# A change to a kernel

A Trainium2 kernel in raw Bass. Each change is traced through the code before it is run; then its result is given, and at the end why.

## The inputs

The reference program's inputs, by name, type and shape:

~~~text
L0_attn_a_X: float32 [8, 256, 128]
L0_attn_a_Wq: float32 [128, 256]
L0_attn_a_Wk: float32 [128, 256]
L0_attn_a_Wv: float32 [128, 256]
L0_attn_a_Wo: float32 [256, 128]
L0_attn_a_lambda_q1: float32 [16, 8]
L0_attn_a_lambda_k1: float32 [16, 8]
L0_attn_a_lambda_q2: float32 [16, 8]
L0_attn_a_lambda_k2: float32 [16, 8]
L0_attn_a_rms_scale: float32 [16]
L0_attn_b_Wq: float32 [128, 128]
L0_attn_b_Wk: float32 [128, 128]
L0_attn_b_Wv: float32 [128, 128]
L0_attn_b_Wo: float32 [128, 128]
L0_ffn_fc1_A: float32 [32, 128, 64]
L0_ffn_fc1_B: float32 [32, 64, 512]
L0_ffn_fc2_A: float32 [32, 512, 64]
L0_ffn_fc2_B: float32 [32, 64, 128]
L0_ffn_fc1_logits: float32 [32]
L0_ffn_fc2_logits: float32 [32]
~~~

## The kernel

This version passes the check below. Parts that the changes do not touch are left out, as marked.

~~~python
from contextlib import ExitStack
import numpy as np
import concourse.bass as bass
from concourse import mybir
F32 = mybir.dt.float32
BF16 = mybir.dt.bfloat16
I32 = mybir.dt.int32
ALU = mybir.AluOpType
ACT = mybir.ActivationFunctionType
AX = mybir.AxisListType.X
P = 128
SEQS, SEQ, D = 8, 256, 128
TILES = SEQS * SEQ // P
FIRST = 1
TPS = SEQ // P
HEADS, DH = 16, 8
DV = 2 * DH
MAPS = 2 * HEADS
F = 512
FCH = F // P
PRIMS, R = 32, 64
KR = PRIMS * R // P
LN_EPS = 1e-5
RMS_EPS = 1e-5
LIN_EPS = 1e-12
LAMBDA_INIT = 0.8
SCALE = float(1.0 / np.sqrt(DH))
NEG = -1e30
Q_PART = (0, 0, 1, 1, 0, 2)
K_PART = (0, 1, 0, 1, 2, 0)
TERMS = len(Q_PART)
SHIFT_ROWS = 2
SROWS = 96
XROWS = P
GMAPS = 16
GROUPS = SEQS * MAPS // GMAPS
UMAPS = 4
UNITS = SEQS * MAPS // UMAPS
UPG = GMAPS // UMAPS
UPS = MAPS // UMAPS
SLOTS = 16
BANKS_U = 3
PROBS = 4
L_SHIFT, L_EXP, L_PV, L_OT, L_VAUG = 4, 6, 8, 9, 5
L_DEN, L_DIFF, L_SQ, L_MS, L_NORM, L_OPT, L_OPROJ, L_STAT = 16, 17, 18, 19, 21, 22, 23, 23
ROOT_SEED = 0x5F3759DF
ROOT_STEPS, ROOT_FIRST = 11, 2
POINTS = 4
def live(index, count):
    return not isinstance(index, int) or 0 <= index < count
def past(value):
    return not isinstance(value, int) or value > 0
def repeat(eng, turns, turn):
    turn(0)
    with eng.Fori(1, turns) as it:
        turn(it)
def hybrid_kernel(nc, X, Wq, Wk, Wv, Wo, lq1, lk1, lq2, lk2, rms_scale, bWq, bWk, bWv, bWo,
# ... lines 58 to 60 left out
    parts_dram = nc.dram_tensor("qk_parts", (SEQS, 12, P, SEQ), BF16, kind="Internal").ap()
    with ExitStack() as ctx:
        def sb(name, shape, dt=F32):
            return ctx.enter_context(nc.sbuf_tensor(name, shape, dt))
        def sem(name):
            return ctx.enter_context(nc.semaphore(name))
        ps = ctx.enter_context(nc.psum_tensor("ps", [P, 8, 512], F32))
        xs = sb("xs", [P, TILES, D])
        moments = sb("moments", [P, TILES, 2])
        stats = sb("stats", [P, TILES, 6])
        shift_ln = sb("shift_ln", [P, TILES])
        moments_new = sb("moments_new", [P, 8, 2])
        rstd = sb("rstd", [P, TILES])
        std = sb("std", [P, TILES])
        eps = sb("eps", [P, 1])
        ident = sb("ident", [P, P])
        ident_bf = sb("ident_bf", [P, P], BF16)
        future_bf = sb("future_bf", [P, UMAPS, P], BF16)
        upto = sb("upto", [P, P])
# ... lines 80 to 103 left out
        qk_parts = sb("qk_parts_sb", [P, 2, 12, SEQ], BF16)
        qk_rest = sb("qk_rest", [P, 2, 2, 512])
# ... lines 106 to 109 left out
        def carve(at, shape, dt=F32, parts=P):
            n = int(np.prod(shape))
            words = n if dt == F32 else n // 2
            ap = arena[0:parts, at:at + words]
            if dt != F32:
                ap = ap.bitcast(dt)
            names = "abcdef"[:len(shape)]
            if len(shape) > 1:
                ap = ap.rearrange(f"p ({' '.join(names)}) -> p {' '.join(names)}",
                                  **{k: s for k, s in zip(names[1:], shape[1:])})
            return ap, at + words
        a1, at = carve(0, (PRIMS * R,))
        b1, at = carve(at, (KR, F))
        a2, at = carve(at, (FCH, PRIMS * R))
        b2, at = carve(at, (KR, D))
        stack23, at = carve(0, (2, 2, GMAPS, SEQ), BF16)
        vaug, at = carve(at, (2, TPS, HEADS, DV + 1))
        probs, at = carve(at, (PROBS, BANKS_U, 512))
        ot_sb, at = carve(at, (2, SEQ))
        o_sb, at = carve(at, (2, TPS, MAPS, DV + 1))
        rowmax, at = carve(at, (2, TPS, GMAPS))
        shift, at = carve(at, (2, SHIFT_ROWS, SEQ), BF16, GMAPS)
        rden, at = carve(at, (TPS, MAPS))
        rden2, at = carve(at, (TPS, HEADS))
        o1, at = carve(at, (TPS, HEADS, DV))
        o2, at = carve(at, (TPS, HEADS, DV))
        o_n, at = carve(at, (TPS, HEADS, DV))
        msum, at = carve(at, (TPS * HEADS,))
        mrms, at = carve(at, (TPS * HEADS,))
        root_half, at = carve(at, (TPS * HEADS,))
        root_tmp, at = carve(at, (TPS * HEADS,))
        oT, at = carve(at, (TPS, 2, P))
        def q_stack(slot):
            return stack01[:, slot, 0] if slot < 2 else stack23[:, slot - 2, 0]
        def k_stack(slot):
            return stack01[:, slot, 1] if slot < 2 else stack23[:, slot - 2, 1]
# ... lines 146 to 154 left out
        tick_pool, tick_dve = sem("tick_pool"), sem("tick_dve")
        small_in = sem("small_in")
        rms_in = sem("rms_in")
        factors_in = [sem(f"factors_in{i}") for i in range(4)]
        consts = sem("consts")
        eps_done = sem("eps_done")
        stats_done = sem("stats_done")
# ... lines 162 to 168 left out
        high_done = sem("high_done")
        rest_done = sem("rest_done")
        mid_done = sem("mid_done")
        low_done = sem("low_done")
# ... lines 173 to 196 left out
        def carry_wait(eng, tick):
            eng.sem_inc(tick, 1)
# ... lines 199 to 213 left out
        FGROUPS = 4 + KR
        with nc.Block() as block:
            @block.sync
            def _(sp):
                sp.dma_start(xs[:, 0:4, :], x_tiles[:, 0:4, :]).then_inc(x_in[0], 16)
                for i, w in enumerate((Wq, Wk, Wv)):
                    sp.dma_start(wqkv[:, i, :], w).then_inc(w_in, 16)
                for i in range(1, 4):
                    sp.dma_start(xs[:, 4 * i:4 * i + 4, :], x_tiles[:, 4 * i:4 * i + 4, :]).then_inc(x_in[i], 16)
                for i, w in enumerate((bWq, bWk, bWv, bWo)):
                    sp.dma_start(wb_raw[:, i, :], w).then_inc(small_in, 16)
                sp.dma_start(wo_raw[:, :, :], Wo.rearrange("(c p) n -> p c n", p=P)).then_inc(small_in, 16)
                for i, w in enumerate((lq1, lk1, lq2, lk2)):
                    sp.dma_start(lam_in[:, i, :],
                                 w.rearrange("h d -> (h d)").partition_broadcast(P)).then_inc(small_in, 16)
                for i, w in enumerate((fc1_logits, fc2_logits)):
                    sp.dma_start(logits[:, i, :], w.partition_broadcast(P)).then_inc(small_in, 16)
                for i in range(P // DV):
                    sp.dma_start(rms_col[DV * i:DV * (i + 1), :],
                                 rms_scale.rearrange("(p a) -> p a", a=1)).then_inc(rms_in, 16)
                sp.dma_start(a1, fc1_A.rearrange("k d r -> d k r")).then_inc(factors_in[0], 16)
                def load_fc1_b(half):
                    c = KR // 2 * half
                    sp.dma_start(b1[:, c:c + KR // 2], fc1_B.rearrange("k r f -> (k r) f")
                                 .rearrange("(c p) f -> p c f", p=P)[:, c:c + KR // 2]).then_inc(factors_in[1], 16)
                def load_fc2_a(chunk):
                    sp.dma_start(a2[:, chunk, :], fc2_A[:, chunk * P:(chunk + 1) * P, :].rearrange("k f r -> f k r"))\
                      .then_inc(factors_in[2], 16)
                for it in range(SEQS // 2):
                    for u in range(2):
                        sp.wait_ge(low_done, 2 * (2 * it + u) + 2)
                        sp.dma_start(parts_dram[2 * it + u].rearrange("c p t -> p c t"),
                                     qk_parts[:, u]).then_inc(parts_out[u], 16)
                    if it < 2:
                        load_fc1_b(it)
                    if it > 0:
                        load_fc2_a(it - 1)
                load_fc2_a(FCH - 1)
                sp.dma_start(b2, fc2_B.rearrange("k r f -> (k r) f").rearrange("(c p) f -> p c f", p=P))\
                  .then_inc(factors_in[3], 16)
                for u in range(2):
                    sp.wait_ge(parts_out[u], 16 * SEQS // 2)
                sp.wait_ge(consts, 11)
                for g in range(2):
                    load_stack(sp, g, g)
            @block.gpsimd
            def _(pool):
                nc.gpsimd.memset(eps[:], LN_EPS).then_inc(eps_done, 1)
                nc.gpsimd.memset(ident[:], 0.0)
                nc.gpsimd.memset(upto[:], 1.0)
                nc.gpsimd.memset(ones[:], 1.0)
                nc.gpsimd.memset(future_bf[:], 0.0).then_inc(consts, 1)
                pool.wait_ge(consts, 1)
                nc.gpsimd.affine_select(out=ident[:], in_=ident[:], compare_op=ALU.not_equal, fill=1.0,
                                        base=0, pattern=[[-1, P]], channel_multiplier=1).then_inc(consts, 1)
                nc.gpsimd.affine_select(out=upto[:], in_=upto[:], compare_op=ALU.is_ge, fill=0.0,
                                        base=0, pattern=[[1, P]], channel_multiplier=-1).then_inc(consts, 1)
                nc.gpsimd.affine_select(out=future_bf[:], in_=future_bf[:], compare_op=ALU.is_ge, fill=NEG,
                                        base=0, pattern=[[0, UMAPS], [-1, P]],
                                        channel_multiplier=1).then_inc(consts, 1)
                pool.wait_ge(consts, 2)
                nc.gpsimd.tensor_copy(ident_bf[:], ident[:]).then_inc(consts, 1)
                nc.gpsimd.memset(values[:, :, :, DV], 1.0)
                for slot in range(2):
                    fill_stacks(pool, slot, consts, 5 + 3 * slot)
                def turn(it):
                    for u in range(2):
                        for side in range(2):
                            pool.wait_ge(mid_done, 2 * (2 * it + u) + side + 1)
                            nc.gpsimd.tensor_tensor(
                                qk_parts[:, u, 8 + 2 * side:10 + 2 * side, :].rearrange("p c t -> p (c t)"),
                                qk_rest[:, u, side, :],
                                qk_parts[:, u, 4 + 2 * side:6 + 2 * side, :].rearrange("p c t -> p (c t)"),
                                op=ALU.subtract).then_inc(low_done, 1)
                repeat(pool, SEQS // 2, turn)
            @block.scalar
            def _(act):
                act.wait_ge(eps_done, 1)
                for i in range(4):
                    c = slice(4 * i, 4 * i + 4)
                    act.wait_ge(moments_done, 4 * i + 4)
                    nc.scalar.activation(std[:, c], moments[:, c, 1], ACT.Sqrt, bias=eps[:, 0:1]).then_inc(std_done, 1)
                def turn(it):
                    for u in range(2):
                        b = 2 * it + u
                        act.wait_ge(xT_done, b + 1)
                        nc.scalar.copy(xnT1[:, u, :], ps[:, 4 * u, 0:SEQ]).then_inc(xnT_done, 1)
                    for u in range(2):
                        b = 2 * it + u
                        if past(it):
                            act.wait_ge(parts_out[u], 16 * it)
                        for side in range(2):
                            act.wait_ge(proj_done, 3 * b + side + 1)
                            nc.scalar.copy(
                                qk_parts[:, u, 2 * side:2 * side + 2, :].rearrange("p c t -> p (c t)"),
                                ps[:, 4 * u + 1 + side, :]).then_inc(high_done, 1)
                        act.wait_ge(proj_done, 3 * b + 3)
                        for t in range(TPS):
                            last = nc.scalar.copy(values[:, TPS * b + t, :, 0:DV],
                                                  ps[:, 4 * u + 3, t * 256:(t + 1) * 256]
                                                  .rearrange("p (h d) -> p h d", h=HEADS))
                        last.then_inc(v_done, 1)
                repeat(act, SEQS // 2, turn)
                for i in range(2):
                    act.wait_ge(s_lg, 2)
                    nc.scalar.activation(lg_exp[:, i, :], logits[:, i, :], ACT.Exp, bias=lg_negmax[:, i:i + 1],
                                         accum_out=lg_sum[:, i:i + 1]).then_inc(s_lge, 1)
                act.wait_ge(s_lam, 2)
                nc.scalar.activation(lam_exp[:], lam_sum[:], ACT.Exp).then_inc(s_lame, 1)
                act.wait_ge(wbT_ps, 1)
                nc.scalar.copy(wbT[:].rearrange("p a b -> p (a b)"), ps[:, 4, :]).then_inc(wbT_done, 1)
                act.wait_ge(s_mix, 7)
                for i in range(5, FGROUPS, 2):
                    act.wait_ge(fT_ps, i + 1)
                    if i >= 8:
                        act.wait_ge(acc_done, i - 3)
                    nc.scalar.activation(a2T[:, (i - 4) % 4, :], ps[:, i % 2, :], ACT.Copy,
                                         scale=mix_col[:, 1, i - 4:i - 3]).then_inc(fT_done_act, 1)
                act.wait_ge(acc_done, FGROUPS)
                nc.scalar.copy(w2[:].rearrange("p a b -> p (a b)"), ps[:, 3, :]).then_inc(w12_done, 1)
            @block.vector
            def _(dve):
                for t in range(TILES):
                    if t % 4 == 0:
                        dve.wait_ge(x_in[t // 4], 16)
                    nc.vector.bn_stats(stats[:, t, :], xs[:, t, :]).then_inc(stats_done, 1)
                    if t % 4 == 3:
                        for j in range(t - 3, t + 1):
                            dve.wait_ge(stats_done, t + 1)
                            nc.vector.bn_aggr(moments[:, j, :], stats[:, j, :]).then_inc(moments_done, 1)
                for i in range(4):
                    c = slice(4 * i, 4 * i + 4)
                    dve.wait_ge(std_done, i + 1)
                    nc.vector.reciprocal(rstd[:, c], std[:, c]).then_inc(rstd_done, 1)
                def turn(it):
                    dve.wait_ge(rstd_done, it + 1)
                    if past(it):
                        dve.wait_ge(xT_done, 2 * it)
                    for u in range(2):
                        for t in range(TPS):
                            tile = 2 * (2 * it + u) + t
                            last = nc.vector.tensor_scalar(xn1[:, u, t, :], xs[:, tile, :],
                                                           moments[:, tile, 0:1], rstd[:, bass.ds(tile, 1)],
                                                           op0=ALU.subtract, op1=ALU.mult)
                        last.then_inc(xn_done, 1)
                    for u in range(2):
                        b = 2 * it + u
                        for side in range(2):
                            dve.wait_ge(high_done, 2 * b + side + 1)
                            if past(it):
                                dve.wait_ge(low_done, 4 * it)
                            nc.vector.tensor_tensor(
                                qk_rest[:, u, side, :], ps[:, 4 * u + 1 + side, :],
                                qk_parts[:, u, 2 * side:2 * side + 2, :].rearrange("p c t -> p (c t)"),
                                op=ALU.subtract).then_inc(rest_done, 1)
                        for side in range(2):
                            dve.wait_ge(rest_done, 2 * b + side + 1)
                            nc.vector.tensor_copy(
                                qk_parts[:, u, 4 + 2 * side:6 + 2 * side, :].rearrange("p c t -> p (c t)"),
                                qk_rest[:, u, side, :]).then_inc(mid_done, 1)
                repeat(dve, SEQS // 2, turn)
                dve.wait_ge(small_in, 16 * 11)
                for i in range(2):
                    nc.vector.tensor_reduce(out=lg_negmax[:, i:i + 1], in_=logits[:, i, :], axis=AX, op=ALU.max,
                                            negate=True).then_inc(s_lg, 1)
                for i in range(2):
                    nc.vector.tensor_tensor(lam_prod[:, i, :], lam_in[:, 2 * i, :], lam_in[:, 2 * i + 1, :],
                                            op=ALU.mult).then_inc(s_mix, 1)
                for i in range(2):
                    dve.wait_ge(s_mix, i + 1)
# ... lines 384 to 386 left out
                dve.wait_ge(s_lge, 2)
                nc.vector.reciprocal(lg_inv[:], lg_sum[:]).then_inc(s_mix, 1)
                dve.wait_ge(s_mix, 3)
                for i in range(2):
# ... lines 391 to 421 left out
            def _(pe):
                pe.wait_ge(consts, 5)
                pe.wait_ge(w_in, 16 * 3)
                def turn(it):
                    for u in range(2):
                        b = 2 * it + u
                        pe.wait_ge(xn_done, b + 1)
                        if past(it):
                            pe.wait_ge(xnT_done, 2 * it)
                        for t in range(TPS):
                            last = nc.tensor.transpose(ps[:, 4 * u, t * P:(t + 1) * P], xn1[:, u, t, :], ident[:])
                        last.then_inc(xT_done, 1)
                    for u in range(2):
                        b = 2 * it + u
                        pe.wait_ge(xnT_done, b + 1)
                        if past(it):
                            pe.wait_ge(rest_done, 4 * it)
                        for side in range(2):
                            for c in range(2):
                                last = nc.tensor.matmul(ps[:, 4 * u + 1 + side, c * SEQ:(c + 1) * SEQ],
                                                        wqkv[:, side, c * P:(c + 1) * P], xnT1[:, u, :],
                                                        start=True, stop=True)
                            last.then_inc(proj_done, 1)
                        if past(it):
                            pe.wait_ge(v_done, 2 * it)
                        for t in range(TPS):
                            last = nc.tensor.matmul(ps[:, 4 * u + 3, t * 256:(t + 1) * 256],
                                                    xnT1[:, u, t * P:(t + 1) * P], wqkv[:, 2, :],
                                                    start=True, stop=True)
                        last.then_inc(proj_done, 1)
# ... lines 452 to 458 left out
                def factor_transposes(i):
                    if i >= 2:
                        if i - 2 < 4 or i % 2 == 0:
                            pe.wait_ge(fT_done, min(i - 1, 4) + max(0, (i - 2 - 4) // 2 + 1))
                        else:
                            pe.wait_ge(fT_done_act, (i - 2 - 5) // 2 + 1)
                    for j in range(4):
                        if i < 4:
                            c = 4 * i + j
                            src = a1[:, c * P:(c + 1) * P]
                        else:
                            src = a2[:, j, (i - 4) * P:(i - 3) * P]
                        last = nc.tensor.transpose(ps[:, i % 2, j * P:(j + 1) * P], src, ident[:])
                    last.then_inc(fT_ps, 1)
                def factor_products(i):
                    if i < 4 or i % 2 == 0:
                        pe.wait_ge(fT_done, min(i + 1, 4) + max(0, (i - 4) // 2 + 1))
                    else:
                        pe.wait_ge(fT_done_act, (i - 5) // 2 + 1)
                    for j in range(4):
                        if i < 4:
                            c = 4 * i + j
                            last = nc.tensor.matmul(ps[:, 2, :], a1T[:, c, :], b1[:, c, :],
                                                    start=(c == 0), stop=(c == KR - 1))
                        else:
                            c = i - 4
                            last = nc.tensor.matmul(ps[:, 3, j * P:(j + 1) * P], a2T[:, c % 4, j * P:(j + 1) * P],
                                                    b2[:, c, :], start=(c == 0 and j == 0),
                                                    stop=(c == KR - 1), skip_group_check=True)
                    last.then_inc(acc_done, 1)
                for i in range(FGROUPS + 2):
                    if i == 0:
                        pe.wait_ge(factors_in[0], 16)
                    if i == 2:
                        pe.wait_ge(factors_in[1], 16 * 2)
                    if i == 4:
                        pe.wait_ge(factors_in[2], 16 * FCH)
                    if i == 6:
                        pe.wait_ge(factors_in[3], 16)
                    if i < FGROUPS:
                        factor_transposes(i)
                    if i >= 2:
# ... lines 501 to 510 left out
        scoredT = sem("scoredT")
# ... lines 512 to 530 left out
        S_BANK, T_BANK, O_BANK, OT_BANK, M_BANK = 0, 2, 4, 6, 7
        TAIL = UPS + 1
        TAIL_OUT = L_OPT - UPS
# ... lines 534 to 542 left out
        def unit(it, j, lag):
            return SLOTS * it + j - lag
        def group(it, j, lag):
            return (SLOTS // UPG) * it + (j - lag) // UPG
        def seq(it, j, lag):
            return (SLOTS // UPS) * it + (j - lag) // UPS
        def oprojs_before(it, j):
            return (SLOTS // UPS) * it + (j - L_OPROJ - 1) // UPS + 1
        def shifts_before(it, j):
            return (SLOTS // UPG) * it + (j - L_SHIFT - 1) // UPG + 1
# ... lines 553 to 555 left out
            def store_shift(g, slot):
                sp.wait_ge(shift_lo, g + 1)
                for part in range(SHIFT_ROWS):
                    sp.dma_start(q_stack(slot)[SROWS + part:SROWS + part + 1], shift[:, slot % 2, part, :])\
                      .then_inc(shift_in[slot], 16)
# ... lines 561 to 892 left out
        BT = 4
        PAIR = 2
        PT = PAIR * BT
        at = 0
        hT, at = carve(at, (PAIR, FCH, BT * P))
        f_xn, at = carve(at, (PAIR, BT, D))
        f_xnT, at = carve(at, (PAIR, BT * P))
        feed_end = at
        def feed_sems(tag):
            return {k: sem(f"{tag}_{k}") for k in "std rstd xn xT xnT up gelu down res st mom stored".split()}
        F1, F2 = feed_sems("f1"), feed_sems("f2")
        def half_std(act, half, done):
            c = slice(PT * half, PT * half + PT)
            nc.scalar.activation(std[:, c], moments[:, c, 1], ACT.Sqrt, bias=eps[:, 0:1]).then_inc(done, 1)
        def half_rstd(dve, half, std_sem, done):
            c = slice(PT * half, PT * half + PT)
            dve.wait_ge(std_sem, half + 1)
            nc.vector.reciprocal(rstd[:, c], std[:, c]).then_inc(done, 1)
            dve.wait_ge(done, half + 1)
        def half_shift(dve, half, done):
            c = slice(PT * half, PT * half + PT)
            nc.vector.scalar_tensor_tensor(out=shift_ln[:, c], in0=moments[:, c, 0], scalar=-1.0, in1=rstd[:, c],
                                           op0=ALU.mult, op1=ALU.mult).then_inc(done, 1)
        def feed_norm_scalar(act, S, turn):
            half_std(act, turn, S["std"])
            for u in range(PAIR):
                act.wait_ge(S["xT"], PAIR * turn + u + 1)
                nc.scalar.copy(f_xnT[:, u, :], ps[:, u, :]).then_inc(S["xnT"], 1)
        def feed_gelu_scalar(act, S, turn):
            for u in range(PAIR):
                k = PAIR * turn + u
                if turn > 0:
                    act.wait_ge(S["down"], k - 1)
                for c in range(FCH):
                    act.wait_ge(S["up"], FCH * k + c + 1)
                    nc.scalar.activation(hT[:, u, c, :], ps[:, 2 + c, :], ACT.Gelu_apprx_tanh)\
                        .then_inc(S["gelu"], 1)
        def feed_norm_vector(dve, S, turn):
            half_rstd(dve, turn, S["std"], S["rstd"])
            if turn > 0:
                dve.wait_ge(S["xT"], PAIR * turn)
            for u in range(PAIR):
                for t in range(BT):
                    tile = BT * (PAIR * turn + u) + t
                    last = nc.vector.tensor_scalar(f_xn[:, u, t, :], xs[:, tile, :], moments[:, tile, 0:1],
                                                   rstd[:, tile:tile + 1], op0=ALU.subtract, op1=ALU.mult)
                last.then_inc(S["xn"], 1)
        def feed_residual_vector(dve, S, turn):
            for u in range(PAIR):
                k = PAIR * turn + u
                x4 = xs[:, BT * k:BT * k + BT, :].rearrange("p t d -> p (t d)")
                dve.wait_ge(S["down"], k + 1)
                nc.vector.tensor_tensor(x4, ps[:, 6 + u, :], x4, op=ALU.add).then_inc(S["res"], 1)
                if S is F1:
                    dve.wait_ge(S["res"], k + 1)
                    token_moments(dve, tick_dve, BT * k, BT, S["st"], S["mom"], k, at=TPS)
        def feed_norm_tensor(pe, S, turn):
            for u in range(PAIR):
                pe.wait_ge(S["xn"], PAIR * turn + u + 1)
                if turn > 0:
                    pe.wait_ge(S["xnT"], PAIR * (turn - 1) + u + 1)
                for t in range(BT):
                    last = nc.tensor.transpose(ps[:, u, t * P:(t + 1) * P], f_xn[:, u, t, :], ident[:])
                last.then_inc(S["xT"], 1)
        def feed_up_tensor(pe, S, turn):
            for u in range(PAIR):
                k = PAIR * turn + u
                pe.wait_ge(S["xnT"], k + 1)
                for c in range(FCH):
                    if k > 0:
                        pe.wait_ge(S["gelu"], FCH * (k - 1) + c + 1)
                    nc.tensor.matmul(ps[:, 2 + c, :], w1[:, c * P:(c + 1) * P], f_xnT[:, u, :],
                                     start=True, stop=True).then_inc(S["up"], 1)
        def feed_down_tensor(pe, S, turn, last_bank_free):
            for u in range(PAIR):
                k = PAIR * turn + u
                pe.wait_ge(S["gelu"], FCH * (k + 1))
                if turn > 0:
                    pe.wait_ge(S["res"], k - 1)
                if u == 1:
                    pe.wait_ge(*last_bank_free)
                for t in range(BT):
                    for c in range(FCH):
                        last = nc.tensor.matmul(ps[:, 6 + u, t * D:(t + 1) * D], hT[:, u, c, t * P:(t + 1) * P],
                                                w2[:, c, :], start=(c == 0), stop=(c == FCH - 1))
                last.then_inc(S["down"], 1)
# ... lines 979 to 985 left out
        EG = 3
        at = feed_end
        xn, at = carve(at, (2, TPS, D))
        xnT, at = carve(at, (2, TPS * P))
        low, at = carve(at, (2, TPS, 2 * D))
        phi, at = carve(at, (2, TPS, 2 * D))
        vb, at = carve(at, (2, TPS, D))
        kv, at = carve(at, (2, TPS, E1, D))
        prod, at = carve(at, (2, E1, D))
        nd, at = carve(at, (2, TPS, E1, HEADS))
        inv, at = carve(at, (2, TPS, HEADS))
        o, at = carve(at, (2, TPS, D))
        oT_l, at = carve(at, (2, TPS * P))
        names = ("std rstd ln xn xT xnT qkv neg exp phi v kv pre prod nd inv oraw o oT oTs out res st mom").split()
        L = {k: sem(f"l_{k}") for k in names}
        PROJ, SUM, BACK = 1, 2, 3
# ... lines 1002 to 1046 left out
        def linear_scalar(act, amid):
            def emit(it, u):
                b = 2 * it + u
                if live(b, SEQS):
                    if past(b - 1):
                        act.wait_ge(L["xT"], b - 1)
                    for t in range(TPS):
                        tile = TPS * b + t
                        last = nc.scalar.activation(xn[:, u, t, :], xs[:, tile, :], ACT.Identity,
                                                    bias=shift_ln[:, bass.ds(tile, 1)],
                                                    scale=rstd[:, bass.ds(tile, 1)])
                    last.then_inc(L["xn"], 1)
                b, w = 2 * it + u - PROJ, (u - PROJ) % 2
                if live(b, SEQS):
                    for t in range(TPS):
                        act.wait_ge(L["qkv"], TPS * b + t + 1)
                        if past(b - 1):
                            act.wait_ge(L["phi"], TPS * (b - 1))
                        nc.scalar.activation(low[:, w, t, :], ps[:, 1 + t, 0:2 * D], ACT.Relu,
                                             scale=-1.0).then_inc(L["neg"], 1)
                        if past(b - 1):
                            act.wait_ge(L["kv"], 2 * TPS * (b - 1))
                        nc.scalar.copy(vb[:, w, t, :], ps[:, 1 + t, 2 * D:3 * D]).then_inc(L["v"], 1)
                        act.wait_ge(L["neg"], TPS * b + t + 1)
                        nc.scalar.activation(low[:, w, t, :], low[:, w, t, :], ACT.Exp, scale=-1.0)\
                            .then_inc(L["exp"], 1)
                b = 2 * it + u
                if live(b, SEQS):
                    act.wait_ge(L["xT"], b + 1)
                    if past(b - 1):
                        act.wait_ge(L["qkv"], TPS * (b - 1))
                    nc.scalar.copy(xnT[:, u, :], ps[:, 0, 0:TPS * P]).then_inc(L["xnT"], 1)
                b, w = 2 * it + u - BACK, (u - BACK) % 2
                if live(b, SEQS):
                    act.wait_ge(L["oT"], FIRST + b + 1)
                    if past(b - 1):
                        act.wait_ge(L["out"], FIRST + b - 1)
                    nc.scalar.copy(oT_l[:, w, :], ps[:, 7, 0:TPS * P]).then_inc(L["oTs"], 1)
            slots(act, emit, amid)
# ... lines 1086 to 1198 left out
        with nc.Block() as block:
            @block.sync
            def _(sp):
                attend_sync(sp)
                feed_store_sync(sp)
            @block.gpsimd
            def _(pool):
                attend_gpsimd(pool, lambda slot: None)
                linear_gpsimd(pool, lambda slot: None)
            @block.scalar
            def _(act):
                def amid_attend(slot):
                    if slot == TAIL:
                        act.wait_ge(mom2_done, FIRST + 2 * SEQS // 2)
                        feed_norm_scalar(act, F1, 0)
                    if slot == TAIL_OUT:
                        feed_gelu_scalar(act, F1, 0)
                def amid_linear(slot):
                    if slot == 0:
                        act.wait_ge(mom2_done, FIRST + 2 * SEQS)
                        feed_norm_scalar(act, F1, 1)
                        act.wait_ge(F1["mom"], 2 * PAIR)
                        act.wait_ge(F1["rstd"], 2)
                        half_std(act, 0, L["std"])
                        feed_gelu_scalar(act, F1, 1)
                        act.wait_ge(L["ln"], 1)
                    if slot == 1:
                        act.wait_ge(F1["mom"], 4 * PAIR)
                        half_std(act, 1, L["std"])
                    if slot == 4:
                        act.wait_ge(L["ln"], 2)
                    if slot == SEQS + 1:
                        act.wait_ge(L["mom"], 2 * SEQS // 2)
                        act.wait_ge(L["rstd"], 2)
                        feed_norm_scalar(act, F2, 0)
                    if slot == SEQS + 2:
                        feed_gelu_scalar(act, F2, 0)
                attend_scalar(act, amid_attend)
                linear_scalar(act, amid_linear)
                act.wait_ge(L["mom"], 2 * SEQS)
                feed_norm_scalar(act, F2, 1)
                feed_gelu_scalar(act, F2, 1)
            @block.vector
            def _(dve):
                def amid_attend(slot):
                    if slot == TAIL:
                        dve.wait_ge(scoredT, BANKS_U * UNITS)
                        feed_norm_vector(dve, F1, 0)
                    if slot == TAIL_OUT + 1:
                        feed_residual_vector(dve, F1, 0)
                def amid_linear(slot):
                    if slot == 0:
                        feed_norm_vector(dve, F1, 1)
                        dve.wait_ge(F1["xn"], 2 * PAIR)
                        half_rstd(dve, 0, L["std"], L["rstd"])
                        half_shift(dve, 0, L["ln"])
                    if slot == 1:
                        feed_residual_vector(dve, F1, 1)
                        half_rstd(dve, 1, L["std"], L["rstd"])
                        half_shift(dve, 1, L["ln"])
                    if slot == SEQS + 1:
                        dve.wait_ge(L["xn"], SEQS)
                        feed_norm_vector(dve, F2, 0)
                    if slot == SEQS + 2:
                        feed_residual_vector(dve, F2, 0)
                attend_vector(dve, amid_attend)
                linear_vector(dve, amid_linear)
                feed_norm_vector(dve, F2, 1)
                feed_residual_vector(dve, F2, 1)
            @block.tensor
            def _(pe):
                def amid_attend(slot):
                    if slot == TAIL:
                        pe.wait_ge(maxed, BANKS_U * UNITS)
                        feed_norm_tensor(pe, F1, 0)
                        pe.wait_ge(exp_done, BANKS_U * UNITS)
                        pe.wait_ge(ot_copied, UNITS)
                        feed_up_tensor(pe, F1, 0)
                        pe.wait_ge(o_copied, UNITS)
                        feed_down_tensor(pe, F1, 0, (resid_done, FIRST + SEQS - 1))
                        pe.wait_ge(F1["res"], PAIR)
                def amid_linear(slot):
                    if slot == 0:
                        feed_norm_tensor(pe, F1, 1)
                        feed_up_tensor(pe, F1, 1)
                        pe.wait_ge(F1["xnT"], 2 * PAIR)
                    if slot == 1:
                        feed_down_tensor(pe, F1, 1, (resid_done, FIRST + SEQS))
                    if slot == 2:
                        pe.wait_ge(F1["res"], 2 * PAIR)
                    if slot == SEQS + 1:
                        pe.wait_ge(L["xnT"], SEQS)
                        pe.wait_ge(L["phi"], TPS * SEQS)
                        feed_norm_tensor(pe, F2, 0)
                    if slot == SEQS + 2:
                        pe.wait_ge(L["prod"], 2 * EG * SEQS)
                        feed_up_tensor(pe, F2, 0)
                        feed_down_tensor(pe, F2, 0, (L["res"], SEQS - 1))
                        pe.wait_ge(F2["res"], PAIR)
                attend_tensor(pe, amid_attend)
                linear_tensor(pe, amid_linear)
                feed_norm_tensor(pe, F2, 1)
                feed_up_tensor(pe, F2, 1)
                feed_down_tensor(pe, F2, 1, (L["res"], SEQS))
_INS = ['L0_attn_a_X', 'L0_attn_a_Wq', 'L0_attn_a_Wk', 'L0_attn_a_Wv', 'L0_attn_a_Wo',
# ... lines 1304 to 1307 left out
_OUTS = [((SEQS, SEQ, D), 'float32')]
def kernel(**inputs):
# ... lines 1310 to 1315 left out
    for name in _INS:
        a = _np.ascontiguousarray(inputs[name])
        arrays[f"in_{name}_dram"] = a
        args.append(nc.dram_tensor(f"in_{name}_dram", a.shape, _mybir.dt.from_np(a.dtype), kind="ExternalInput").ap())
    for i, (shape, dtype) in enumerate(_OUTS):
        dt = _mybir.dt.from_np(_np.dtype(dtype))
        args.append(nc.dram_tensor(f"out_{i}_dram", shape, dt, kind="ExternalOutput").ap())
# ... lines 1323 to 1326 left out
~~~

## The check

Each version is built for the chip and then run in the instruction-level simulator with its race detector on. The run must end, and the outputs must be finite and agree with the reference within bounds. A version can fail by a data race, a semaphore race, a deadlock, NaN or inf, wrong values, a read of memory that it has not written, or a refusal by the build. The simulator fills memory that was never written with NaN and refuses most reads of bytes that still belong to an earlier tile.

## Change 1, to the kernel above

~~~diff
--- before.py
+++ after.py
@@ -73,6 +73,7 @@
         rstd = sb("rstd", [P, TILES])
         std = sb("std", [P, TILES])
         eps = sb("eps", [P, 1])
+        junk = sb("junk", [P, 1])
         ident = sb("ident", [P, P])
         ident_bf = sb("ident_bf", [P, P], BF16)
         future_bf = sb("future_bf", [P, UMAPS, P], BF16)
@@ -120,7 +121,7 @@
             return ap, at + words
         a1, at = carve(0, (PRIMS * R,))
         b1, at = carve(at, (KR, F))
-        a2, at = carve(at, (FCH, PRIMS * R))
+        a2, at = carve(at, (FCH, PRIMS, R))
         b2, at = carve(at, (KR, D))
         stack23, at = carve(0, (2, 2, GMAPS, SEQ), BF16)
         vaug, at = carve(at, (2, TPS, HEADS, DV + 1))
@@ -155,7 +156,8 @@
         tick_pool, tick_dve = sem("tick_pool"), sem("tick_dve")
         small_in = sem("small_in")
         rms_in = sem("rms_in")
-        factors_in = [sem(f"factors_in{i}") for i in range(4)]
+        fc1_a_in, fc1_b_in, fc2_b_in = sem("fc1_a_in"), sem("fc1_b_in"), sem("fc2_b_in")
+        fc2_a_in = [sem(f"fc2_a_in{i}") for i in range(4)]
         consts = sem("consts")
         eps_done = sem("eps_done")
         stats_done = sem("stats_done")
@@ -231,14 +233,16 @@
                 for i in range(P // DV):
                     sp.dma_start(rms_col[DV * i:DV * (i + 1), :],
                                  rms_scale.rearrange("(p a) -> p a", a=1)).then_inc(rms_in, 16)
-                sp.dma_start(a1, fc1_A.rearrange("k d r -> d k r")).then_inc(factors_in[0], 16)
+                sp.dma_start(a1, fc1_A.rearrange("k d r -> d k r")).then_inc(fc1_a_in, 16)
                 def load_fc1_b(half):
                     c = KR // 2 * half
                     sp.dma_start(b1[:, c:c + KR // 2], fc1_B.rearrange("k r f -> (k r) f")
-                                 .rearrange("(c p) f -> p c f", p=P)[:, c:c + KR // 2]).then_inc(factors_in[1], 16)
-                def load_fc2_a(chunk):
-                    sp.dma_start(a2[:, chunk, :], fc2_A[:, chunk * P:(chunk + 1) * P, :].rearrange("k f r -> f k r"))\
-                      .then_inc(factors_in[2], 16)
+                                 .rearrange("(c p) f -> p c f", p=P)[:, c:c + KR // 2]).then_inc(fc1_b_in, 16)
+                def load_fc2_a(quarter):
+                    c = slice(PRIMS // 4 * quarter, PRIMS // 4 * (quarter + 1))
+                    for j in range(FCH):
+                        sp.dma_start(a2[:, j, c], fc2_A[c, j * P:(j + 1) * P].rearrange("k p r -> p k r"))\
+                          .then_inc(fc2_a_in[quarter], 16)
                 for it in range(SEQS // 2):
                     for u in range(2):
                         sp.wait_ge(low_done, 2 * (2 * it + u) + 2)
@@ -248,9 +252,9 @@
                         load_fc1_b(it)
                     if it > 0:
                         load_fc2_a(it - 1)
-                load_fc2_a(FCH - 1)
+                load_fc2_a(3)
                 sp.dma_start(b2, fc2_B.rearrange("k r f -> (k r) f").rearrange("(c p) f -> p c f", p=P))\
-                  .then_inc(factors_in[3], 16)
+                  .then_inc(fc2_b_in, 16)
                 for u in range(2):
                     sp.wait_ge(parts_out[u], 16 * SEQS // 2)
                 sp.wait_ge(consts, 11)
@@ -345,6 +349,21 @@
                     c = slice(4 * i, 4 * i + 4)
                     dve.wait_ge(std_done, i + 1)
                     nc.vector.reciprocal(rstd[:, c], std[:, c]).then_inc(rstd_done, 1)
+                def split(it, u):
+                    b = 2 * it + u
+                    for side in range(2):
+                        dve.wait_ge(high_done, 2 * b + side + 1)
+                        if past(b):
+                            dve.wait_ge(low_done, 2 * b)
+                        nc.vector.tensor_tensor(
+                            qk_rest[:, u, side, :], ps[:, 4 * u + 1 + side, :],
+                            qk_parts[:, u, 2 * side:2 * side + 2, :].rearrange("p c t -> p (c t)"),
+                            op=ALU.subtract).then_inc(rest_done, 1)
+                    for side in range(2):
+                        dve.wait_ge(rest_done, 2 * b + side + 1)
+                        nc.vector.tensor_copy(
+                            qk_parts[:, u, 4 + 2 * side:6 + 2 * side, :].rearrange("p c t -> p (c t)"),
+                            qk_rest[:, u, side, :]).then_inc(mid_done, 1)
                 def turn(it):
                     dve.wait_ge(rstd_done, it + 1)
                     if past(it):
@@ -356,22 +375,11 @@
                                                            moments[:, tile, 0:1], rstd[:, bass.ds(tile, 1)],
                                                            op0=ALU.subtract, op1=ALU.mult)
                         last.then_inc(xn_done, 1)
-                    for u in range(2):
-                        b = 2 * it + u
-                        for side in range(2):
-                            dve.wait_ge(high_done, 2 * b + side + 1)
-                            if past(it):
-                                dve.wait_ge(low_done, 4 * it)
-                            nc.vector.tensor_tensor(
-                                qk_rest[:, u, side, :], ps[:, 4 * u + 1 + side, :],
-                                qk_parts[:, u, 2 * side:2 * side + 2, :].rearrange("p c t -> p (c t)"),
-                                op=ALU.subtract).then_inc(rest_done, 1)
-                        for side in range(2):
-                            dve.wait_ge(rest_done, 2 * b + side + 1)
-                            nc.vector.tensor_copy(
-                                qk_parts[:, u, 4 + 2 * side:6 + 2 * side, :].rearrange("p c t -> p (c t)"),
-                                qk_rest[:, u, side, :]).then_inc(mid_done, 1)
+                    if past(it):
+                        split(it - 1, 1)
+                    split(it, 0)
                 repeat(dve, SEQS // 2, turn)
+                split(SEQS // 2 - 1, 1)
                 dve.wait_ge(small_in, 16 * 11)
                 for i in range(2):
                     nc.vector.tensor_reduce(out=lg_negmax[:, i:i + 1], in_=logits[:, i, :], axis=AX, op=ALU.max,
@@ -467,7 +475,7 @@
                             c = 4 * i + j
                             src = a1[:, c * P:(c + 1) * P]
                         else:
-                            src = a2[:, j, (i - 4) * P:(i - 3) * P]
+                            src = a2[:, j, 2 * (i - 4):2 * (i - 3)].rearrange("p k r -> p (k r)")
                         last = nc.tensor.transpose(ps[:, i % 2, j * P:(j + 1) * P], src, ident[:])
                     last.then_inc(fT_ps, 1)
                 def factor_products(i):
@@ -488,13 +496,13 @@
                     last.then_inc(acc_done, 1)
                 for i in range(FGROUPS + 2):
                     if i == 0:
-                        pe.wait_ge(factors_in[0], 16)
+                        pe.wait_ge(fc1_a_in, 16)
                     if i == 2:
-                        pe.wait_ge(factors_in[1], 16 * 2)
-                    if i == 4:
-                        pe.wait_ge(factors_in[2], 16 * FCH)
+                        pe.wait_ge(fc1_b_in, 16 * 2)
+                    if i >= 4 and (i - 4) % 4 == 0 and i < FGROUPS:
+                        pe.wait_ge(fc2_a_in[(i - 4) // 4], 16 * FCH)
                     if i == 6:
-                        pe.wait_ge(factors_in[3], 16)
+                        pe.wait_ge(fc2_b_in, 16)
                     if i < FGROUPS:
                         factor_transposes(i)
                     if i >= 2:
@@ -899,25 +907,35 @@
         f_xnT, at = carve(at, (PAIR, BT * P))
         feed_end = at
         def feed_sems(tag):
-            return {k: sem(f"{tag}_{k}") for k in "std rstd xn xT xnT up gelu down res st mom stored".split()}
+            return {k: sem(f"{tag}_{k}") for k in "std rstd ln xn xT xnT up gelu down res st mom stored".split()}
         F1, F2 = feed_sems("f1"), feed_sems("f2")
-        def half_std(act, half, done):
+        def load_table(act, function):
+            nc.scalar.activation(junk[:], eps[:], function)
+        def half_std(act, half, S):
             c = slice(PT * half, PT * half + PT)
-            nc.scalar.activation(std[:, c], moments[:, c, 1], ACT.Sqrt, bias=eps[:, 0:1]).then_inc(done, 1)
-        def half_rstd(dve, half, std_sem, done):
+            nc.scalar.activation(std[:, c], moments[:, c, 1], ACT.Sqrt, bias=eps[:, 0:1]).then_inc(S["std"], 1)
+        def half_rstd(dve, half, S):
             c = slice(PT * half, PT * half + PT)
-            dve.wait_ge(std_sem, half + 1)
-            nc.vector.reciprocal(rstd[:, c], std[:, c]).then_inc(done, 1)
-            dve.wait_ge(done, half + 1)
-        def half_shift(dve, half, done):
-            c = slice(PT * half, PT * half + PT)
+            dve.wait_ge(S["std"], half + 1)
+            nc.vector.reciprocal(rstd[:, c], std[:, c]).then_inc(S["rstd"], 1)
+            dve.wait_ge(S["rstd"], half + 1)
             nc.vector.scalar_tensor_tensor(out=shift_ln[:, c], in0=moments[:, c, 0], scalar=-1.0, in1=rstd[:, c],
-                                           op0=ALU.mult, op1=ALU.mult).then_inc(done, 1)
+                                           op0=ALU.mult, op1=ALU.mult).then_inc(S["ln"], 1)
+        def normed_rows(act, out_tile, tile):
+            return nc.scalar.activation(out_tile, xs[:, tile, :], ACT.Identity, bias=shift_ln[:, bass.ds(tile, 1)],
+                                        scale=rstd[:, bass.ds(tile, 1)])
         def feed_norm_scalar(act, S, turn):
-            half_std(act, turn, S["std"])
+            act.wait_ge(S["ln"], turn + 1)
+            if turn > 0:
+                act.wait_ge(S["xT"], PAIR * turn)
+            for u in range(PAIR):
+                for t in range(BT):
+                    last = normed_rows(act, f_xn[:, u, t, :], BT * (PAIR * turn + u) + t)
+                last.then_inc(S["xn"], 1)
             for u in range(PAIR):
                 act.wait_ge(S["xT"], PAIR * turn + u + 1)
                 nc.scalar.copy(f_xnT[:, u, :], ps[:, u, :]).then_inc(S["xnT"], 1)
+            load_table(act, ACT.Gelu_apprx_tanh)
         def feed_gelu_scalar(act, S, turn):
             for u in range(PAIR):
                 k = PAIR * turn + u
@@ -927,16 +945,6 @@
                     act.wait_ge(S["up"], FCH * k + c + 1)
                     nc.scalar.activation(hT[:, u, c, :], ps[:, 2 + c, :], ACT.Gelu_apprx_tanh)\
                         .then_inc(S["gelu"], 1)
-        def feed_norm_vector(dve, S, turn):
-            half_rstd(dve, turn, S["std"], S["rstd"])
-            if turn > 0:
-                dve.wait_ge(S["xT"], PAIR * turn)
-            for u in range(PAIR):
-                for t in range(BT):
-                    tile = BT * (PAIR * turn + u) + t
-                    last = nc.vector.tensor_scalar(f_xn[:, u, t, :], xs[:, tile, :], moments[:, tile, 0:1],
-                                                   rstd[:, tile:tile + 1], op0=ALU.subtract, op1=ALU.mult)
-                last.then_inc(S["xn"], 1)
         def feed_residual_vector(dve, S, turn):
             for u in range(PAIR):
                 k = PAIR * turn + u
@@ -954,8 +962,8 @@
                 for t in range(BT):
                     last = nc.tensor.transpose(ps[:, u, t * P:(t + 1) * P], f_xn[:, u, t, :], ident[:])
                 last.then_inc(S["xT"], 1)
-        def feed_up_tensor(pe, S, turn):
-            for u in range(PAIR):
+        def feed_up_tensor(pe, S, turn, blocks=range(PAIR)):
+            for u in blocks:
                 k = PAIR * turn + u
                 pe.wait_ge(S["xnT"], k + 1)
                 for c in range(FCH):
@@ -1052,9 +1060,7 @@
                         act.wait_ge(L["xT"], b - 1)
                     for t in range(TPS):
                         tile = TPS * b + t
-                        last = nc.scalar.activation(xn[:, u, t, :], xs[:, tile, :], ACT.Identity,
-                                                    bias=shift_ln[:, bass.ds(tile, 1)],
-                                                    scale=rstd[:, bass.ds(tile, 1)])
+                        last = normed_rows(act, xn[:, u, t, :], tile)
                     last.then_inc(L["xn"], 1)
                 b, w = 2 * it + u - PROJ, (u - PROJ) % 2
                 if live(b, SEQS):
@@ -1210,60 +1216,71 @@
                 def amid_attend(slot):
                     if slot == TAIL:
                         act.wait_ge(mom2_done, FIRST + 2 * SEQS // 2)
+                        half_std(act, 0, F1)
                         feed_norm_scalar(act, F1, 0)
                     if slot == TAIL_OUT:
                         feed_gelu_scalar(act, F1, 0)
+                        load_table(act, ACT.Sqrt)
                 def amid_linear(slot):
                     if slot == 0:
                         act.wait_ge(mom2_done, FIRST + 2 * SEQS)
+                        half_std(act, 1, F1)
+                        act.wait_ge(F1["mom"], 2 * PAIR)
+                        act.wait_ge(F1["rstd"], 1)
+                        half_std(act, 0, L)
                         feed_norm_scalar(act, F1, 1)
-                        act.wait_ge(F1["mom"], 2 * PAIR)
-                        act.wait_ge(F1["rstd"], 2)
-                        half_std(act, 0, L["std"])
-                        feed_gelu_scalar(act, F1, 1)
                         act.wait_ge(L["ln"], 1)
                     if slot == 1:
+                        feed_gelu_scalar(act, F1, 1)
+                        load_table(act, ACT.Exp)
+                    if slot == 3:
                         act.wait_ge(F1["mom"], 4 * PAIR)
-                        half_std(act, 1, L["std"])
+                        act.wait_ge(F1["rstd"], 2)
+                        half_std(act, 1, L)
                     if slot == 4:
                         act.wait_ge(L["ln"], 2)
+                    if slot == SEQS:
+                        act.wait_ge(L["mom"], 2 * SEQS // 2)
+                        act.wait_ge(L["rstd"], 1)
+                        half_std(act, 0, F2)
                     if slot == SEQS + 1:
-                        act.wait_ge(L["mom"], 2 * SEQS // 2)
-                        act.wait_ge(L["rstd"], 2)
                         feed_norm_scalar(act, F2, 0)
                     if slot == SEQS + 2:
                         feed_gelu_scalar(act, F2, 0)
+                        load_table(act, ACT.Sqrt)
                 attend_scalar(act, amid_attend)
                 linear_scalar(act, amid_linear)
                 act.wait_ge(L["mom"], 2 * SEQS)
+                act.wait_ge(L["rstd"], 2)
+                half_std(act, 1, F2)
                 feed_norm_scalar(act, F2, 1)
                 feed_gelu_scalar(act, F2, 1)
             @block.vector
             def _(dve):
                 def amid_attend(slot):
                     if slot == TAIL:
-                        dve.wait_ge(scoredT, BANKS_U * UNITS)
-                        feed_norm_vector(dve, F1, 0)
+                        half_rstd(dve, 0, F1)
                     if slot == TAIL_OUT + 1:
                         feed_residual_vector(dve, F1, 0)
                 def amid_linear(slot):
                     if slot == 0:
-                        feed_norm_vector(dve, F1, 1)
+                        half_rstd(dve, 1, F1)
+                        dve.wait_ge(F1["xn"], PAIR)
+                        half_rstd(dve, 0, L)
+                    if slot == 2:
+                        feed_residual_vector(dve, F1, 1)
+                    if slot == 3:
                         dve.wait_ge(F1["xn"], 2 * PAIR)
-                        half_rstd(dve, 0, L["std"], L["rstd"])
-                        half_shift(dve, 0, L["ln"])
-                    if slot == 1:
-                        feed_residual_vector(dve, F1, 1)
-                        half_rstd(dve, 1, L["std"], L["rstd"])
-                        half_shift(dve, 1, L["ln"])
-                    if slot == SEQS + 1:
-                        dve.wait_ge(L["xn"], SEQS)
-                        feed_norm_vector(dve, F2, 0)
+                        half_rstd(dve, 1, L)
+                    if slot == SEQS:
+                        dve.wait_ge(L["xn"], SEQS // 2)
+                        half_rstd(dve, 0, F2)
                     if slot == SEQS + 2:
                         feed_residual_vector(dve, F2, 0)
                 attend_vector(dve, amid_attend)
                 linear_vector(dve, amid_linear)
-                feed_norm_vector(dve, F2, 1)
+                dve.wait_ge(L["xn"], SEQS)
+                half_rstd(dve, 1, F2)
                 feed_residual_vector(dve, F2, 1)
             @block.tensor
             def _(pe):
@@ -1280,11 +1297,13 @@
                 def amid_linear(slot):
                     if slot == 0:
                         feed_norm_tensor(pe, F1, 1)
-                        feed_up_tensor(pe, F1, 1)
+                        feed_up_tensor(pe, F1, 1, [0])
                         pe.wait_ge(F1["xnT"], 2 * PAIR)
                     if slot == 1:
+                        feed_up_tensor(pe, F1, 1, [1])
+                        pe.wait_ge(F1["gelu"], FCH * (2 * PAIR - 1) + 1)
+                    if slot == 2:
                         feed_down_tensor(pe, F1, 1, (resid_done, FIRST + SEQS))
-                    if slot == 2:
                         pe.wait_ge(F1["res"], 2 * PAIR)
                     if slot == SEQS + 1:
                         pe.wait_ge(L["xnT"], SEQS)
~~~

### Trace

1. Hunks in order.
 - `junk` [P, 1] fp32 is added.
 - `a2` is reshaped to (FCH, PRIMS, R).
 - `factors_in` becomes `fc1_a_in`, `fc1_b_in`, `fc2_b_in` and four `fc2_a_in`.
 - SP loads fc2_A by quarters of PRIMS, four DMAs each.
 - DVE gets `split(it, u)`, and the u=1 split runs one turn later.
 - PE takes `a2` slices as two prims, and waits per quarter.
 - `feed_sems` gains `ln`. `half_rstd` absorbs `half_shift`. `load_table` and `normed_rows` are new. The feed norm moves from DVE (`feed_norm_vector`) to ACT (`feed_norm_scalar`).
 - `feed_up_tensor` takes `blocks`.
 - The `amid_*` hooks on ACT, DVE and PE move steps between slots 0–3, SEQS and the tail.

2. fc2_A contents. `a2` keeps 4·32·64 = 8192 words, so later carves do not move. For quarter 0, `c` = 0:8. The source `fc2_A[c, j*P:(j+1)*P]` is [8,128,64], rearranged to [128,8,64]; the destination `a2[:, j, c]` is [128,8,64]. Group i=4 reads prims 0:2, i=7 reads 6:8, i=8 reads 8:10 and i=19 reads 30:32. The flattened 2·64 = 128 columns are contiguous and equal the old columns (i-4)·128 onward.

3. Are the quarter waits right? Each quarter gets 4 DMAs of 16, so 64 = `16 * FCH`. PE waits at i = 4, 8, 12, 16 on indices 0..3; `i < FGROUPS` (20) excludes i=20. SP calls `load_fc2_a` with 0, 1, 2 in turns 1..3, then 3. Each wait is for the full total of its semaphore, so no partial DMA completion can meet it.

4. Can the delayed split deadlock? In turn 0 DVE writes xn for b=0,1, then runs split(0,0). In turn 1 it waits `xT_done` 2, writes xn, then runs split(0,1), b=1: `high_done` 3 and 4, `low_done` 2. ACT reaches high_done 4 in its turn 0, and Pool gives low_done 2 from the mids of split(0,0). PE in turn 1 waits `rest_done` 4, which split(0,1) supplies without needing PE's turn 1 projections. A middle trip, it=2: split(1,1) has b=3, waiting high_done 8 and low_done 6; split(2,0) has b=4, low_done 8, met by Pool from the split just made. After the loop, split(3,1) waits high_done 16 and low_done 14. No cycle appears.

5. Does the new `low_done` bound still protect `qk_rest`? Slot u was last read by Pool for b-2, needing 2(b-1) increments; the wait is 2b, which is stricter. For b=0 there is no earlier reader. The mid rows of `qk_parts` were drained by the store of b-2; ACT waits `parts_out[u]` before `high_done`, which DVE waits on. PE overwrites the projection banks only after `rest_done` 4·it, which covers both splits of the previous turn.

6. The removed `dve.wait_ge(scoredT, BANKS_U * UNITS)` guarded `f_xn`. In the arena `hT` takes words 0..4095, `f_xn` 4096..5119 and `f_xnT` up to 6143; `stack23` holds 16384·2/4 = 8192 words from 0, so `f_xn` lies on stacks PE reads. ACT now writes it at TAIL = 9. The exponentials have lag 6: in the draining trip the last unit is at j=5, before slot 9. An exponential consumes a scored bank, so ACT should already have waited on every `scoredT`; PE's last stack reads would then precede. The body of `attend_scalar` is left out, so this rests on lag and data flow.

7. F1 half 0 on ACT: `half_std(act, 0, F1)` raises std to 1. DVE `half_rstd` makes rstd 1, waits for it, then writes `shift_ln` and raises ln to 1. ACT waits ln 1 and writes `f_xn` with scale and bias; x·rstd − mean·rstd is the old value. The Identity form with [P,1] scale and bias is legal by what the Trainium skill's ScalarE page says of per-partition pointers. DVE's later overwrite of `xs` and `moments` follows `down`, which depends on ACT's xn.

8. Slot 0 of the linear phase. ACT raises F1 std to 2, waits F1 mom 4 and F1 rstd 1, then overwrites std[:, 0:8]; rstd 1 is the reciprocal that read those bytes. DVE makes F1 ln 2, waits F1 xn 2 (both turn 0 blocks normed), then replaces rstd and shift_ln 0:8 and raises L ln 1. ACT norms turn 1 after ln 2 and xT 2. DVE needs L std 1, which ACT issues before its ln 2 wait, so neither blocks the other.

9. Splitting the up products. PE slot 0: k=2 waits gelu 5..8 from turn 0, then F1 xnT 4 frees banks 0 and 1. ACT leaves slot 0 without gelu. Slot 1: ACT's gelu k=2 consumes up 9..12, letting PE's k=3 pass gelu 9..12. PE then waits gelu `4*3+1` = 13, so the k=3 read of bank 2 has finished. Printed ACT code reads QKV from banks 1 and 2 (`ps[:, 1 + t, ...]`). Could another linear stage touch banks 3–5 in slot 1? SUM is 2, so sums of sequence 0 belong to slot 2, where `feed_down_tensor` first waits gelu 16. The banks in `linear_tensor` are left out; nothing printed conflicts.

10. Slot 2: PE's down k=2,3 wait res 1 and 2; DVE's residual in the same slot supplies res 3 and 4, on which PE then waits. DVE's slot 1 work concerns sequence 0's projection, available from PE and ACT slot 1, so the later residual closes no visible loop.

11. Slot 3: ACT waits F1 mom 8 and rstd 2, then writes std half 1; DVE waits F1 xn 4 before replacing rstd half 1. Slot 4 waits L ln 2, exactly where b=4 starts tile 8. Slot 8: L mom 8 means sequences 0..3, produced by slot 6; DVE waits L xn 4 before overwriting half 0. The tail waits mom 16, rstd 2 and xn 8 for half 1.

12. F2's `f_xn` writes follow F1 xT 4, awaited in ACT's own turn 1. PE's slot 9 wait for phi 16 depends on slot 8 work only, so ACT's wait on F2 xT is met.

13. `junk`: the input `eps` was awaited through `eps_done`, sqrt, exp and gelu of 1e-5 are finite, and nobody reads `junk`. Repeated writes are all on ACT, a strict FIFO by the Trainium skill's TensorE page, with increment-and-wait chains between them. `junk` itself holds 4 bytes per partition and five more semaphores are made. All four callers of `feed_norm_vector` are gone, as are those of `half_shift`.

14. Weighing: no printed count or lifetime fails. The riskiest new access is ACT's write of `f_xn` over `stack23`, closed by the exponentials ending before slot 9; next is bank 2, closed by gelu 13. Hidden bank use in `linear_tensor` is the residual doubt. A pass is forecast.

Verdict before the run: it passes the check (chance of passing: 80 in 100).

### Result

The version passed the check.

## Why change 1 passed

A near version failed with a semaphore race:

~~~text
SemaphoreRace: PE (I-760) waits for semaphore $111 factors_in2 >= 128, which can be met by SP (I-97) (incremented it to 80), SP (I-98) (incremented it to 96), SP (I-99) (incremented it to 112), SP (I-100) (incremented it to 128) and also by SP (I-109) (incremented it to 208), SP (I-110) (incremented it to 224), SP (I-111) (incremented it to 240), SP (I-112) (incremented it to 256): on hardware the wait may pass after either.
~~~

From that version to this one (the hunks that bear on the fault; one other is left out):

~~~diff
--- before.py
+++ after.py
@@ -157,5 +157,6 @@
         small_in = sem("small_in")
         rms_in = sem("rms_in")
-        factors_in = [sem(f"factors_in{i}") for i in range(4)]
+        fc1_a_in, fc1_b_in, fc2_b_in = sem("fc1_a_in"), sem("fc1_b_in"), sem("fc2_b_in")
+        fc2_a_in = [sem(f"fc2_a_in{i}") for i in range(4)]
         consts = sem("consts")
         eps_done = sem("eps_done")
@@ -233,14 +234,14 @@
                     sp.dma_start(rms_col[DV * i:DV * (i + 1), :],
                                  rms_scale.rearrange("(p a) -> p a", a=1)).then_inc(rms_in, 16)
-                sp.dma_start(a1, fc1_A.rearrange("k d r -> d k r")).then_inc(factors_in[0], 16)
+                sp.dma_start(a1, fc1_A.rearrange("k d r -> d k r")).then_inc(fc1_a_in, 16)
                 def load_fc1_b(half):
                     c = KR // 2 * half
                     sp.dma_start(b1[:, c:c + KR // 2], fc1_B.rearrange("k r f -> (k r) f")
-                                 .rearrange("(c p) f -> p c f", p=P)[:, c:c + KR // 2]).then_inc(factors_in[1], 16)
+                                 .rearrange("(c p) f -> p c f", p=P)[:, c:c + KR // 2]).then_inc(fc1_b_in, 16)
                 def load_fc2_a(quarter):
                     c = slice(PRIMS // 4 * quarter, PRIMS // 4 * (quarter + 1))
                     for j in range(FCH):
                         sp.dma_start(a2[:, j, c], fc2_A[c, j * P:(j + 1) * P].rearrange("k p r -> p k r"))\
-                          .then_inc(factors_in[2], 16)
+                          .then_inc(fc2_a_in[quarter], 16)
                 for it in range(SEQS // 2):
                     for u in range(2):
@@ -496,11 +497,11 @@
                 for i in range(FGROUPS + 2):
                     if i == 0:
-                        pe.wait_ge(factors_in[0], 16)
+                        pe.wait_ge(fc1_a_in, 16)
                     if i == 2:
-                        pe.wait_ge(factors_in[1], 16 * 2)
+                        pe.wait_ge(fc1_b_in, 16 * 2)
                     if i >= 4 and (i - 4) % 4 == 0 and i < FGROUPS:
-                        pe.wait_ge(factors_in[2], 16 * FCH * ((i - 4) // 4 + 1))
+                        pe.wait_ge(fc2_a_in[(i - 4) // 4], 16 * FCH)
                     if i == 6:
-                        pe.wait_ge(factors_in[3], 16)
+                        pe.wait_ge(fc2_b_in, 16)
                     if i < FGROUPS:
                         factor_transposes(i)
~~~

The easiest place to break was the quartered fc2_A load. PE transposes `a2` one quarter at a time, while DMAs for later quarters may be in flight.

In the near version all sixteen loads raised `factors_in[2]`, and PE waited for `16 * FCH * ((i - 4) // 4 + 1)`. The message's 128 is the wait at i = 8. Increments to 80, 96, 112 and 128 are likely quarter 1; those to 208 through 256 are likely `load_fc2_a(3)`. Later loads could therefore fill the count while a quarter 1 DMA had not landed.

The rule comes from the message. The Trainium skill's DMA page agrees: DMAs in flight that share a semaphore can meet a running threshold early, and completion is not FIFO per issuing engine.

Here `.then_inc(fc2_a_in[quarter], 16)` gives each quarter its own semaphore. `pe.wait_ge(fc2_a_in[(i - 4) // 4], 16 * FCH)` waits for 64, the full total of four DMAs, so no other quarter can contribute. The original kernel was safe with one semaphore because its single wait, `16 * FCH`, was also the total. The same holds for `fc1_b_in`, with 2 loads and a wait for 32.

The trace in hindsight. The forecast was right. Step 3 decided it: four DMAs of 16 make 64, the whole total of each `fc2_a_in` semaphore, which is what the near version lacked. The closing step ranked `f_xn` over `stack23` as the riskiest access, but the near run tests the quarter waits instead. Step 6 rested on the left-out body of `attend_scalar`, step 9 on bank use in `linear_tensor`, and step 12 on the left-out producers of `phi`. The pass settles those doubts for the simulator only; chip behaviour was not run.

To carry over. When one wait for a whole set of DMA loads becomes several waits for parts of it, check that each wait asks for the full total of a semaphore that no other load in flight raises, or that each increment it does not count is ordered after the wait or after the increments it counts.
